# A change to a kernel

A Trainium2 kernel in raw Bass. Each change is traced through the code before it is run; then its result is given, and at the end why.

## The inputs

From the reference program:

~~~python
kernel_name = 'mk_perceiver_d2_seqx_r8_a295b5'
~~~

The reference program's inputs, by name, type and shape:

~~~text
x: float32 [16, 64, 512]
ctx_4096: float32 [16, 1601, 512]
L0_xattn_Wq: float32 [512, 512]
L0_xattn_Wk: float32 [512, 128]
L0_xattn_Wv: float32 [512, 128]
L0_xattn_Wo: float32 [512, 512]
L0_attn_A_log: float32 [512, 16]
L0_attn_D: float32 [512]
L0_attn_x_proj_w: float32 [48, 512]
L0_attn_dt_proj_w: float32 [512, 16]
L0_attn_dt_proj_b: float32 [512]
L0_ffn_w_gate: float32 [256, 512]
L0_ffn_s_wgate: float32 [256]
L0_ffn_w_up: float32 [256, 512]
L0_ffn_s_wup: float32 [256]
L0_ffn_w_down: float32 [512, 256]
L0_ffn_s_wdown: float32 [512]
L0_ffn_inv_gate: float32 [512]
L0_ffn_inv_up: float32 [512]
L0_ffn_inv_inter: float32 [256]
L1_xattn_Wq: float32 [1536, 512]
L1_xattn_Wk: float32 [384, 512]
L1_xattn_Wv: float32 [384, 512]
L1_xattn_Wo: float32 [512, 1536]
L1_attn_W_in: float32 [2048, 512]
L1_attn_conv_w: float32 [1024, 4]
L1_attn_conv_b: float32 [1024]
L1_attn_Wx: float32 [64, 1024]
L1_attn_dt_ln_w: float32 [32]
L1_attn_b_ln_w: float32 [16]
L1_attn_c_ln_w: float32 [16]
L1_attn_Wdt: float32 [1024, 32]
L1_attn_dt_bias: float32 [1024]
L1_attn_A: float32 [1024, 16]
L1_attn_D_param: float32 [1024]
L1_attn_W_out: float32 [512, 1024]
L1_ffn_W_base: float32 [512, 512]
L1_ffn_b_base: float32 [512]
L1_ffn_W_gate: float32 [8, 512]
L1_ffn_W_thr: float32 [512]
L1_ffn_b_thr: float32 [1]
L1_ffn_A_w: float32 [8, 16, 512]
L1_ffn_B_w: float32 [8, 512, 16]
~~~

## The kernel

This version passes the check below. Parts that the changes do not touch are left out, as marked.

~~~python
from contextlib import ExitStack
import concourse.bass as bass
from concourse import mybir
F32 = mybir.dt.float32
BF16 = mybir.dt.bfloat16
F32R = mybir.dt.float32r
ALU = mybir.AluOpType
ACT = mybir.ActivationFunctionType
AX_X = mybir.AxisListType.X
P = 128
B, S, D = 16, 64, 512
CTX = 1601
NPAIR = B // 2
# ... lines 14 to 100 left out
class TileNorm:
# ... lines 102 to 115 left out
    def power(self, pool, t):
        pool.wait_ge(self.ve_ready, t + 1)
        self.nc.gpsimd.tensor_tensor(self.rstd[:, t:t + 1], self.ve[:, t:t + 1], self.consts["minus_half"], ALU.pow
                                     ).then_inc(self.rstd_ready, 1)
# ... lines 120 to 125 left out
    def transposes(self, pe, t):
        pe.wait_ge(self.xn_ready, t + 1)
        for c in range(DC):
            last = self.nc.tensor.transpose(self.bank(t)[:, P * c:P * c + P], self.xn[:, t % 2, P * c:P * c + P],
                                            self.consts["ident"][:, :])
        last.then_inc(self.t_full, 1)
    def out(self, act, t):
        act.wait_ge(self.t_full, t + 1)
        self.nc.scalar.activation(self.XnT[:, :, bass.ts(t, P)], self.bank(t).rearrange("p (c n) -> p c n", c=DC),
                                  ACT.Copy).then_inc(self.t_out, 1)
# ... lines 136 to 291 left out
def project_out(nc, consts, tag, X, o_scratch, rec_scratch, Wo, heads, hd):
    G = 4
    QT = 256
    with ExitStack() as stack:
        r = Region(nc, stack, tag)
        wo = r.sb("wo", [P, G, D])
        oT = r.sb("oT", [P, G, TOK])
        on = r.sb("on", [P, G, TOK])
        rec = r.sb("rec", [heads, G, TOK])
# ... lines 301 to 307 left out
        with nc.Block() as block:
# ... lines 309 to 324 left out
            def _(dve):
# ... lines 326 to 328 left out
                for t in range(NPAIR):
                    dve.wait_ge(o_in[t * P // QT], 16 * heads)
                    dve.wait_ge(spread, t + 1)
                    nc.vector.tensor_tensor(on[:, :, bass.ts(t, P)], oT[:, :, bass.ts(t, P)],
                                            psR[:, t % 2, :].rearrange("p (g t) -> p g t", g=G), ALU.mult
# ... lines 334 to 339 left out
            def _(pe):
# ... lines 341 to 350 left out
                for t in range(NPAIR):
# ... lines 352 to 354 left out
                    for g in range(G):
                        last = nc.tensor.matmul(ps[:, t % 4, :], on[:, g, bass.ts(t, P)], wo[:, g, :],
                                                start=(g == 0), stop=(g == G - 1))
# ... lines 358 to 361 left out
def l0_attention(nc, consts, X, x_rows, ctx_in, Wq, Wk, Wv, Wo, k_scratch, q_scratch, o_scratch, den_scratch):
    H, G, HD = 8, 4, 16
    HQ = G * S
# ... lines 365 to 370 left out
    NC = len(CH)
# ... lines 372 to 382 left out
    def projection(j, g, k):
        for c in range(NC if j + 1 < B else 0):
            if g == 0:
                first, count = K_STEPS[c]
                if first <= k < first + count:
                    n = len(PASSES) // count
                    return ("K", j + 1, c), range(n * (k - first), n * (k - first) + n)
# ... lines 390 to 395 left out
    with ExitStack() as stack:
# ... lines 397 to 445 left out
        def step_body(first):
# ... lines 447 to 449 left out
            def nth_y(key):
                kind, b, c = key
                if first:
                    return c if kind == "K" else NC + 2 * c + "VT".index(kind)
                return 3 * NC * (b - 1) + (c if kind == "K" else NC + 2 * c + "VT".index(kind))
# ... lines 455 to 462 left out
            def reload(sp, m):
                b, c = split_of(m + 2)
                if b < B:
                    k0, w = CH[c]
                    sp.wait_ge(lo_ready, m + 1)
                    sp.dma_start(land[:, c % 2, :, 0:w], ctx_in[b, :, :, k0:k0 + w]).then_inc(landed[c % 2], 16)
            def stack_k(sp, b, c):
                k0, w = CH[c]
                n = nth_k(b, c)
                sp.wait_ge(k_split, n + 1)
                if n >= NC:
                    sp.wait_ge(k_stacked[c], 64 * (n // NC))
                sp.dma_start(k_scratch[:, :, k0:k0 + w].rearrange("j p n -> p j n"),
                             Khl[:, c % 2, :, 0:w].bitcast(F32)).then_inc(k_out, 16)
                sp.wait_ge(k_out, 16 * (n + 1))
                for o in range(2):
                    for row, count in ((0, MROW), (MROW + 2, HD)):
                        at = slice(64 * o + row, 64 * o + row + count)
                        sp.dma_start(Kst[b % 2][at, :, k0:k0 + w].bitcast(F32), k_rows[o, 0:count, :, k0:k0 + w]
                                     ).then_inc(k_stacked[c], 16)
# ... lines 483 to 492 left out
            def split_k(pool, link, b, c):
                n, w = nth_k(b, c), CH[c][1]
                pool.wait_ge(y_free, nth_y(("K", b, c)) + 1)
                if n >= 2:
                    pool.wait_ge(k_out, 16 * (n - 1))
                hi, lo = (Khl[:, c % 2, part, 0:w] for part in range(2))
                link(nc.gpsimd.tensor_copy(hi, Kf[:, c % 2, 0:w]))
                nc.gpsimd.tensor_tensor(lo, Kf[:, c % 2, 0:w], hi.bitcast(F32), ALU.subtract).then_inc(k_split, 1)
            def drain(act, key):
                kind, b, c = key
                w = CH[c][1]
                act.wait_ge(y_full, nth_y(key) + 1)
                if kind == "K":
                    n = nth_k(b, c)
                    if n >= 2:
                        act.wait_ge(k_split, n - 1)
                    to, src = Kf[:, c % 2, 0:w], psY[:, 0:w]
                elif kind == "V":
                    to, src = VT[:, c % 2, 0:w], psY[:, 0:w]
                else:
                    t0, nt = TILES[c]
                    to = V[b % 2][:, t0:t0 + nt, :, 0:HD]
                    src = psY[:, 0:P * nt].rearrange("p (j h d) -> p j h d", j=nt, h=H)
                nc.scalar.activation(to, src, ACT.Copy).then_inc(y_free, 1)
            def read_maxima(dve, link, b, g, between=None):
                for u in range(NU):
                    if between and u == 4:
                        between()
                    x, w = nth_x(b, g, u), CH[u // 4][1]
                    dve.wait_ge(x_full, x + 1)
                    nc.vector.tensor_reduce(mxc[:, u % 4, :, u // 4], psX[:, x % 2, :, 0:w], axis=AX_X, op=ALU.max
                                            ).then_inc(x_free, 1)
                dve.wait_ge(x_free, nth_x(b, g, NU))
                link(nc.vector.tensor_reduce(nm[:, :, :], mxc[:, :, :, :], axis=AX_X, op=ALU.max, negate=True))
                part = [mpz[:, :, MROW + n:P:64] for n in range(2)]
                link(nc.vector.tensor_copy(part[0], nm[:, :, :]))
                nc.vector.tensor_tensor(part[1], nm[:, :, :], part[0].bitcast(F32), ALU.subtract).then_inc(mp_ready, 1)
                x = nth_x(b, g, NU)
                dve.wait_ge(x_full, x + 1)
                for o in range(2):
                    row = 64 * o + MROW
                    ins = nc.vector.tensor_copy(Qst[b % 2][row:row + 2, 2 * g:2 * g + 2, :],
                                                psX[row:row + 2, x % 2, 0, :].rearrange("p (h q) -> p h q", h=2))
                ins.then_inc(x_free, 1)
            def maximum(pe, b, g, u):
                x, c4, pair, qt = nth_x(b, g, u), u // 4, 2 * g + u % 4 // 2, u % 2
                k0, w = CH[c4]
                w += w % 2
                if x >= 2:
                    pe.wait_ge(x_free, x - 1)
                if g == 0 and u % 4 == 0:
                    pe.wait_ge(k_stacked[c4], 64 * (nth_k(b, c4) // NC + 1))
                    if c4 == 0:
                        pe.wait_ge(q_arrived[b % 2], 16 * Q_DMAS * (1 if first else (b + 1) // 2))
                        if b < 2:
                            pe.wait_ge(ones_in, 32)
                            pe.wait_ge(made, 1)
                for o in range(2):
                    rows = slice(64 * o, 64 * o + ROWS)
                    last = nc.tensor.matmul(psX[:, x % 2, o, 0:w], Qst[b % 2][rows, pair, P * qt:P * qt + P],
                                            Kst[b % 2][rows, pair, k0:k0 + w], start=True, stop=True)
                last.then_inc(x_full, 1)
            def max_rows(pe, b, g):
                x = nth_x(b, g, NU)
                pe.wait_ge(x_free, x - 1)
                pe.wait_ge(mp_ready, x // NX + 1)
                for n in range(4):
                    last = nc.tensor.matmul(psX[:, x % 2, 0, bass.ts(n, P)], mpz[:, n, :], identr[:, :],
                                            start=True, stop=True)
                last.then_inc(x_full, 1)
            def project(pe, key, passes):
                kind, b, c4 = key
                if kind == "T" or passes[0] == 0:
                    if nth_y(key):
                        pe.wait_ge(y_free, nth_y(key))
                if kind == "T":
                    for t in range(TILES[c4][1]):
                        last = nc.tensor.transpose(psY[:, bass.ts(t, P)], VT[:, c4 % 2, bass.ts(t, P)],
                                                   consts["ident"][:, :])
                    last.then_inc(y_full, 1)
                    return
                k0, w = CH[c4]
                w += w % 2
                if passes[0] == 0:
                    split_done(pe, b, c4)
                weights = wkp if kind == "K" else wvp
                for n in passes:
                    c, a, a2 = PASSES[n]
                    last = nc.tensor.matmul(psY[:, 0:w], weights[a][:, c, :], ctx_p[a2][:, c, k0:k0 + w],
                                            start=(n == 0), stop=(n == len(PASSES) - 1))
                if n == len(PASSES) - 1:
                    last.then_inc(y_full, 1)
            def high_of_context(act, c):
                k0, w = CH[c]
                act.wait_ge(landed[c % 2], 16 * (c // 2 + 1))
                nc.scalar.activation(ctx_p[0][:, :, k0:k0 + w], land[:, c % 2, :, 0:w], ACT.Copy).then_inc(hi_split, 1)
            def rest_of_context(pool, c):
                k0, w = CH[c]
                pool.wait_ge(hi_split, c + 1)
                nc.gpsimd.tensor_tensor(ctx_p[1][:, :, k0:k0 + w], land[:, c % 2, :, 0:w],
                                        ctx_p[0][:, :, k0:k0 + w].bitcast(F32), ALU.subtract).then_inc(lo_ready, 1)
            def first_batch():
                with nc.Block() as block:
                    @block.sync
                    def _(sp):
# ... lines 598 to 608 stand in the diff
                                sp.dma_start(q_scratch[part, :, b], parts[part][:, b]
                                             ).then_inc(q_first if b.start == 0 else q_rest, 16)
                            if b.start == 0:
                                sp.wait_ge(q_first, 32)
                                queries(sp, 0)
                        for m in range(NC, 2 * NC):
                            reload(sp, m)
                        sp.wait_ge(q_rest, 32)
                        for p in range(2):
                            sp.wait_ge(landed[p], 16 * (NSPLIT // 2 + 1))
                    @block.gpsimd
                    def _(pool):
# ... lines 621 to 654 stand in the diff
                    @block.vector
                    def _(dve):
                        link = Chain(dve, dch)
                        def split_weights(n, hi, lo):
                            raw = VT[:, n, :].rearrange("p (c n) -> p c n", c=DC)
                            link(nc.vector.tensor_copy(hi[:, :, :], raw))
                            nc.vector.tensor_tensor(lo[:, :, :], raw, hi[:, :, :].bitcast(F32), ALU.subtract
                                                    ).then_inc(w_split, 1)
                        dve.wait_ge(wk_loaded, 16)
                        split_weights(0, *wkp)
                        for half in range(2):
                            dve.wait_ge(x_in[half], 16)
                            for t in range(4 * half, 4 * half + 4):
                                norm.statistics(dve, t)
                                if t % 4:
                                    norm.normalise(dve, t - 1)
                            norm.normalise(dve, 4 * half + 3)
                        dve.wait_ge(wv_loaded, 16)
                        split_weights(1, *wvp)
                        for n in range(2 * G):
                            half, g = divmod(n, G)
                            dve.wait_ge(hi_out, n + 1)
                            at = slice(B // 2 * half, B // 2 * half + B // 2)
                            nc.vector.tensor_tensor(Qlo[:, at, g, :], psQ[:, n % 3, :].rearrange("p (b t) -> p b t", t=S),
                                                    Qhi[:, at, g, :].bitcast(F32), ALU.subtract).then_inc(lo_out, 1)
                        read_maxima(dve, link, 0, 0)
                    @block.tensor
                    def _(pe):
                        def transposes(half):
                            for t in range(4 * half, 4 * half + 4):
                                if t >= 4:
                                    pe.wait_ge(norm.t_out, t - 3)
                                norm.transposes(pe, t)
                        def queries_of(n):
                            half, g = divmod(n, G)
                            if n == 0:
                                pe.wait_ge(wq_loaded, 16)
                            pe.wait_ge(norm.t_out, 4 * half + 4)
                            if n >= 3:
                                pe.wait_ge(lo_out, n - 2)
                            for c in range(DC):
                                last = nc.tensor.matmul(psQ[:, n % 3, :], wq[:, c, bass.ts(g, P)],
                                                        XnT[:, c, bass.ts(half, 512)], start=(c == 0),
                                                        stop=(c == DC - 1))
# ... lines 699 to 710 stand in the diff
                            project(pe, ("V", 0, c), range(len(PASSES)))
                            project(pe, ("T", 0, c), None)
                        pe.wait_ge(norm.t_out, NPAIR)
                        for u in range(NU):
                            maximum(pe, 0, 0, u)
                        max_rows(pe, 0, 0)
                r.restart()
            def all_batches():
                N = STEPS * B
                with nc.Block() as block:
                    @block.sync
                    def _(sp):
                        def save(s):
                            sp.wait_ge(o_copied, s + 1)
                            sp.dma_start(o_scratch[s % 2, :, :, bass.ts(s // 2, S)],
                                         OT[:, s % 2, :].rearrange("p (g t) -> p g t", t=S)).then_inc(o_out[s % 2], 16)
                            if s:
                                save_reciprocals(s - 1)
                        def save_reciprocals(s):
                            sp.wait_ge(inverted, s + 1)
                            sp.dma_start(den_scratch[HG * (s % 2):HG * (s % 2) + HG, :, bass.ts(s // 2, S)],
                                         RT[HD:P:32, s % 2, :].rearrange("p (g t) -> p g t", t=S)
                                         ).then_inc(rec_out[s % 2], 16)
                        sp.wait_ge(made, 1)
                        rows_of_ones(sp, 1)
                        for j in range(B):
                            if j > 0:
                                sp.wait_ge(e_full, STEPS * j)
                            if j + 1 < B:
                                queries(sp, j + 1)
                                for c in range(NC):
                                    stack_k(sp, j + 1, c)
                                    if c == 0 and j > 0:
                                        save(2 * j - 1)
                                    if c == 1 and j > 0:
                                        reload(sp, NC * j - 1)
                            else:
                                save(2 * j - 1)
                            save(2 * j)
                            for c in range(NC - 1):
                                reload(sp, NC * j + c)
                        save(2 * B - 1)
                        save_reciprocals(2 * B - 1)
                        for p in range(2):
                            sp.wait_ge(o_out[p], 16 * B)
                            sp.wait_ge(rec_out[p], 16 * B)
                    @block.gpsimd
                    def _(pool):
                        link = Chain(pool, pch)
                        link(nc.gpsimd.memset(V[1][:, :, :, HD:HD + 1], 1.0))
                        nc.gpsimd.memset(Kst[1][:, :, CTX:CTXP].bitcast(F32), 0.0).then_inc(made, 1)
                        for j in range(B - 1):
                            for c in range(NC):
                                split_k(pool, link, j + 1, c)
                            for c in range(NC if j + 2 < B else 0):
                                split_context(pool, link, NC * j + c)
                    @block.scalar
                    def _(act):
                        def sums_out(s):
                            act.wait_ge(probs_used, KT * (s + 1))
                            if s >= 2:
                                act.wait_ge(o_out[s % 2], 16 * (s // 2))
                                act.wait_ge(inverted, s - 1)
                            nc.scalar.activation(OT[:, s % 2, :], psO[:, 0:HQ], ACT.Copy).then_inc(o_copied, 1)
                        for n in range(N):
                            s, k = divmod(n, KT)
                            if k:
                                done, passes = projection(s // 2, s % 2, k - 1)
                                if done and (passes is None or passes[-1] == len(PASSES) - 1):
                                    drain(act, done)
                            if s and k == 1:
                                sums_out(s - 1)
                            if n >= NPR:
                                act.wait_ge(probs_used, n - NPR + 1)
                            act.wait_ge(e_full, n + 1)
                            nc.scalar.activation(probs[0:KW[k], n % NPR, :, :].rearrange("p h q -> p (h q)"),
                                                 psE[0:KW[k], :], ACT.Exp, scale=HD ** -0.5).then_inc(e_free, 1)
                        sums_out(2 * B - 1)
                    @block.vector
                    def _(dve):
# ... lines 791 to 854 left out
        with ExitStack() as inner:
# ... lines 856 to 879 left out
            Qhi = q.sb("Qhi", [P, B, G, S], F32R)
            Qlo = q.sb("Qlo", [P, B, G, S], F32R)
# ... lines 882 to 884 left out
            norm = TileNorm(nc, q, consts, X, XnT, lambda t: psX[:, t % 4 // 2, t % 2, :])
# ... lines 886 to 1023 left out
        link = Chain(pool, self.chain)
# ... lines 1025 to 1031 left out
def l0_ffn(nc, consts, X, W):
# ... lines 1033 to 1035 left out
    with ExitStack() as stack:
# ... lines 1037 to 1060 left out
        with nc.Block() as block:
# ... lines 1062 to 1134 left out
            def _(pool):
                pool.wait_ge(W.loaded, 48)
                def power(t):
                    pool.wait_ge(ve_ready, t + 1)
                    nc.gpsimd.tensor_tensor(rstd[:, t:t + 1], ve[:, t:t + 1], consts["minus_half"], ALU.pow
                                            ).then_inc(rstd_ready, 1)
                power(0)
                for t in range(T):
                    if t + 1 < T:
                        power(t + 1)
# ... lines 1145 to 1192 left out
                def transposes(t):
                    pe.wait_ge(clipped, t + 1)
                    for g in range(2):
                        if t:
                            pe.wait_ge(qT_out, 2 * (t - 1) + g + 1)
                        for c in range(DC):
                            last = nc.tensor.transpose(psT[:, g, bass.ts(c, P)], xs[:, t % 3, g, bass.ts(c, P)],
                                                       consts["ident"][:, :])
                        last.then_inc(t_full, 1)
# ... lines 1202 to 1243 left out
def l1_attention(nc, consts, X, ctx_in, Wq, Wk, Wv, Wo, q_scratch, o_scratch, x_scratch, xn_scratch):
    H, G, HD, T = 4, 4, 96, 3
    M = T * G
# ... lines 1247 to 1251 left out
    NQ = G * S
# ... lines 1253 to 1255 left out
    NC = len(CH)
# ... lines 1257 to 1264 left out
    def keys_of(j, c):
        return [("K", j, c, t) for t in range(T)]
# ... lines 1267 to 1283 left out
    with ExitStack() as stack:
# ... lines 1285 to 1370 left out
        def keys_out(dve, link, j, c, t):
            n = nth_y[("K", j, c, t)]
# ... lines 1373 to 1397 left out
        def place(pe, key):
            n = nth_y[key]
            if n >= 2:
                kind, *which = Y[n - 2]
                if kind == "K":
# ... lines 1403 to 1411 left out
        def keys(pe, j, c, t):
            to = place(pe, ("K", j, c, t))
# ... lines 1414 to 1585 left out
        with nc.Block() as block:
# ... lines 1587 to 1667 left out
            def _(dve):
# ... lines 1669 to 1685 left out
                def normalise(j):
# ... lines 1687 to 1690 left out
                    nc.vector.tensor_tensor(OT[:, :, j % 2, :].rearrange("p (t g) q -> p t g q", t=T),
                                            psO[:, 0:T, :].rearrange("p t (g q) -> p t g q", g=G),
                                            recip[:, :].rearrange("p (g q) -> p g q", g=G).unsqueeze(1)
                                            .broadcast_to([P, T, G, S]), ALU.mult).then_inc(normed, 1)
# ... lines 1695 to 1862 left out
def l1_mamba(nc, consts, X, a, bc_scratch):
# ... lines 1864 to 1869 left out
    with ExitStack() as stack:
# ... lines 1871 to 1878 left out
        with ExitStack() as inner:
# ... lines 1880 to 1894 left out
            with nc.Block() as block:
# ... lines 1896 to 1909 left out
                def _(act):
                    def drain(c):
                        act.wait_ge(full, 2 * c + 1)
                        if c >= 2:
                            act.wait_ge(convd, c - 1)
                        nc.scalar.activation(up[:, c % 2, :, KC - 1:PADDED],
                                             ps[:, 2 * c % 4, :].rearrange("p (b t) -> p b t", b=B), ACT.Copy
                                             ).then_inc(emptied["u"], 1)
# ... lines 1918 to 1929 left out
                    for c in range(C):
                        drain(c)
# ... lines 1932 to 2225 left out
def program(nc, a, out):
    with ExitStack() as stack:
        r = Region(nc, stack, "all")
        X = r.sb("X", [P, NPAIR, D])
# ... lines 2230 to 2307 left out
~~~

## The check

Each version is built for the chip and then run in the instruction-level simulator with its race detector on. The run must end, and the outputs must be finite and agree with the reference within bounds. A version can fail by a data race, a semaphore race, a deadlock, NaN or inf, wrong values, a read of memory that it has not written, or a refusal by the build. The simulator fills memory that was never written with NaN and refuses most reads of bytes that still belong to an earlier tile.

## Change 1, to the kernel above

~~~diff
--- before.py
+++ after.py
@@ -598,11 +598,10 @@
                         sp.wait_ge(ones_made, 1)
                         sp.wait_ge(made, 1)
                         rows_of_ones(sp, 0)
-                        for m in range(NC):
-                            reload(sp, m)
+                        for c in range(NC):
+                            reload(sp, c)
+                            stack_k(sp, 0, c)
                         parts = [part[:, :, :, :].rearrange("p b g t -> p b (g t)").bitcast(F32) for part in (Qhi, Qlo)]
-                        for c in range(NC):
-                            stack_k(sp, 0, c)
                         for b, units in ((slice(0, 1), G), (slice(1, B), 2 * G)):
                             for part, ready in ((0, hi_out), (1, lo_out)):
                                 sp.wait_ge(ready, units)
@@ -621,34 +620,39 @@
                         link = Chain(pool, pch)
                         for c in range(NC):
                             rest_of_context(pool, c)
-                            if c < 1:
-                                continue
-                            split_k(pool, link, 0, c - 1)
-                            for t in range(4 * (c - 1), 4 * c if c < NC - 1 else 0):
-                                norm.power(pool, t)
-                        split_k(pool, link, 0, NC - 1)
+                            if c == 0:
+                                for t in range(4):
+                                    norm.power(pool, t)
+                            split_k(pool, link, 0, c)
+                            if c == 0:
+                                for t in range(4, NPAIR):
+                                    norm.power(pool, t)
                         for c in range(NC):
                             split_context(pool, link, NC + c)
                     @block.scalar
                     def _(act):
-                        high_of_context(act, 0)
-                        high_of_context(act, 1)
-                        drain(act, ("K", 0, 0))
-                        high_of_context(act, 2)
-                        drain(act, ("K", 0, 1))
-                        for t in range(4):
-                            norm.out(act, t)
-                        high_of_context(act, 3)
-                        drain(act, ("K", 0, 2))
-                        for t in range(4, NPAIR):
-                            norm.out(act, t)
-                        drain(act, ("K", 0, 3))
-                        for n in range(2 * G):
+                        def high_queries(n):
                             half, g = divmod(n, G)
                             act.wait_ge(q_full, n + 1)
                             nc.scalar.activation(Qhi[:, B // 2 * half:B // 2 * half + B // 2, g, :],
                                                  psQ[:, n % 3, :].rearrange("p (b t) -> p b t", t=S), ACT.Copy
                                                  ).then_inc(hi_out, 1)
+                        high_of_context(act, 0)
+                        drain(act, ("K", 0, 0))
+                        for t in range(NPAIR):
+                            norm.out(act, t)
+                        high_of_context(act, 1)
+                        drain(act, ("K", 0, 1))
+                        high_of_context(act, 2)
+                        high_queries(0)
+                        high_queries(1)
+                        drain(act, ("K", 0, 2))
+                        high_of_context(act, 3)
+                        high_queries(2)
+                        high_queries(3)
+                        drain(act, ("K", 0, 3))
+                        for n in range(G, 2 * G):
+                            high_queries(n)
                         for c in range(NC):
                             drain(act, ("V", 0, c))
                             drain(act, ("T", 0, c))
@@ -699,12 +703,16 @@
                             last.then_inc(q_full, 1)
                         pe.wait_ge(w_split, 1)
                         project(pe, ("K", 0, 0), range(len(PASSES)))
+                        transposes(0)
+                        transposes(1)
                         project(pe, ("K", 0, 1), range(len(PASSES)))
-                        transposes(0)
+                        queries_of(0)
+                        queries_of(1)
                         project(pe, ("K", 0, 2), range(len(PASSES)))
-                        transposes(1)
+                        queries_of(2)
+                        queries_of(3)
                         project(pe, ("K", 0, 3), range(len(PASSES)))
-                        for n in range(2 * G):
+                        for n in range(G, 2 * G):
                             queries_of(n)
                         pe.wait_ge(w_split, 2)
                         for c in range(NC):
~~~

### Trace

1. The diff, in order.
 - SP, `first_batch`: the two loops `reload(sp, m)` and `stack_k(sp, 0, c)` become one alternating loop. It touches `land`, `landed`, `k_scratch`, `k_out`, `Kst` and `k_stacked`.
 - Pool: `rest_of_context(c)` is followed by `split_k(c)` instead of `split_k(c - 1)`. `power(0..3)` comes before `split_k(0)` and `power(4..7)` after it.
 - ACT: `high_queries(n)` is a function. The new order is H0, dK0, out 0..7, H1, dK1, H2, hq0, hq1, dK2, H3, hq2, hq3, dK3, hq4..7.
 - PE: K0, transposes 0..7, K1, q0, q1, K2, q2, q3, K3, q4..7.

2. Does PE start? K0 waits `w_split` 1, the first DVE work after `wk_loaded`. `nth_y` of K0 is 0, so no `y_free` wait applies. `split_done(pe, 0, 0)` is left out; chunk 0 is produced by H0 and `rest_of_context(0)`, both first on their queues. K0 raises `y_full` to 1, and dK0 raises `y_free` to 1.

3. Could K0 read columns that H1 has not yet written, now that H1 comes later? The operand is `ctx_p[a2][:, c, k0:k0 + w]` after `w += w % 2`, which crosses into the next chunk only if `w` is odd. `VT[:, c % 2, 0:w]` is transposed in `TILES[c][1]` blocks of 128 into `V[b % 2][:, t0:t0 + nt]`, so a non-final chunk must be a whole number of 128-column tiles. Only the last chunk can take the odd width of 1601. `CH` itself is left out, but the printed tiling supports no crossing.

4. Do the eight transposes close before K1? Pool runs rest0 and then power 0..3, waiting `ve_ready` 1..4 from DVE statistics 0..3. None of these needs PE. DVE normalises 0..3, and PE transposes them on `xn_ready`. Pool's `split_k(0)` waits `y_free` 1, which dK0 gives before any `norm.out`. Power 4..7 follow, feeding normalise 4..7. PE transpose 4 waits `t_out` 1, transpose 7 waits `t_out` 4; ACT is in its out loop right after dK0. All eight complete without H1.

5. Are the transpose banks safe? `bank(t)` is `psX[:, t % 4 // 2, t % 2, :]`: t=4 reuses the bank of t=0, and `t_out >= t - 3` is 1 there. At t=7 the wait is 4, the drain of t=3. K uses `psY` and queries use `psQ`, under other names. The PE wait `norm.t_out, NPAIR` still stands before the maxima that use `psX`.

6. K1 round. ACT runs H1 (`landed[1]` 16). Pool, after power 7, runs rest1. PE K1 waits `y_free` 1 and chunk 1. dK1 waits `y_full` 2, and as n=1 it has no `k_split` wait. Pool `split_k(1)` waits `y_free` 2, which dK1 supplies. H2 waits `landed[0]` 32; `reload(0)` needs only `lo_ready` 1 and is issued before `stack_k(0, 0)`. This round completes.

7. Does SP now block a load that ACT needs? `stack_k(0, 0)` waits `k_split` 1 and then `k_out` 16, neither of which needs H2 or H3. `reload(1)` waits `lo_ready` 2 and loads split 3. H3 waits for it at `landed[1]` 32. `stack_k(0, 1)` needs `k_split` 2 from step 6. `reload(2)` waits `lo_ready` 3, which comes from H2 and Pool rest2, placed after `split_k(1)`. `stack_k(0, 2)` needs `k_split` 3; `reload(3)` needs `lo_ready` 4; `stack_k(0, 3)` needs `k_split` 4. Each is supplied from an earlier position, shown next.

8. K2 and queries. q0 and q1 wait `wq_loaded` and `t_out` 4, already 8. hq0 and hq1 wait `q_full` 1 and 2. K2 waits `y_free` 2 and chunk 2. dK2 (n=2) waits `k_split` 1. `split_k(2)` waits `y_free` 3 and `k_out` 16, given by `stack_k(0, 0)`. q3 waits `lo_out` 1: DVE, after normalise 7 and the `wv` split, waits `hi_out` 1, given by hq0. The loading of `wv` is left out and nothing printed ties it to a later K.

9. K3. H3 comes before hq2; hq2 and hq3 wait `q_full` 3 and 4, which PE issues before K3. Pool rest3 follows `split_k(2)`. dK3 waits `y_full` 4 and `k_split` 2. `split_k(3)` waits `k_out` 32, from `stack_k(0, 1)`, which SP reaches after `reload(1)`. q4 waits `lo_out` 2, q7 waits 5; hq4..7 follow dK3 and DVE follows them. No cycle appears.

10. Buffer reuse. `Kf` slot 0 is rewritten by dK2 only after `k_split` 1, which fires on the `lo` subtraction, the last reader. `Khl` slot 0 is rewritten after `k_out` 16, slot 1 after 32. `land` slot 0 is overwritten by `reload(0)` after `lo_ready` 1, and rest0 itself waited `hi_split` 1, so both readers have finished. `psY` is rewritten only after `y_free`. `psQ[:, 0]` at q3 waits `lo_out` 1, whose DVE read waited `hi_out` 1, covering ACT's read too.

11. Semaphores shared by DMAs. The Trainium skill's DMA page warns that two DMAs in flight on one semaphore can fill each other's count. `reload(2)` adds to `landed[0]` only after `lo_ready` 3, hence after `landed[0]` reached 32 for H2. `reload(3)` follows `lo_ready` 4 and so H3's 32. `k_out` is waited in full inside each `stack_k`. `k_stacked[c]` is read only as the total of 64. No partial total is mistaken for a finished one.

12. The tail. After the stacks, SP waits `hi_out` 4 and `lo_out` 4, then 8 of each, all produced before the V work. Then `reload(NC)` waits `lo_ready` 5 from `split_context(4)`, whose data `reload(2)` loaded. `split_context` is left out, but its order after `split_k(3)` is the old one. `Qhi` and `Qlo` are separate allocations, so earlier writes of them collide with nothing printed. The V and T order and `nth_y` are the same, K being 0..3 still.

13. The pool chain: `power` is unlinked and sits between complete `split_k` calls. It touches `rstd`, `ve` and its own semaphores, which meet no `Khl` byte. `rstd_ready` still counts t in order.

14. Weighing: the riskiest access is the alternating SP queue feeding H3. It closes because `stack_k(0, 0)`, which depends on K0, dK0 and `split_k(0)`, needs neither H2 nor H3, with `sp.wait_ge(k_split, n + 1)` at 1. The remaining doubt lies in left-out helpers such as `split_done` and the `wv` load. The forecast is a pass with the new interleaving.

Verdict before the run: it passes the check (chance of passing: 87 in 100).

### Result

The version passed the check. It also gave the right result on a Trainium2 chip.

## Why change 1 passed

A near version deadlocked:

~~~text
DeadlockException: Deadlock detected!
simulate(): machine quiescent with 44 timeline(s) still parked — deadlock:
  core 0 I-114: parked on SemWait { wait: SyncWait { sync_type: semaphore, id: 112, ant_name: Some("A_ctx_split"), wait_mode: sem_ge_imm, wait_value: Some(4), wait_reg: None }, receive_overhead_ns: 0 }
  core 0 I-205: parked on SemWait { wait: SyncWait { sync_type: semaphore, id: 114, ant_name: Some("A_k_out"), wait_mode: sem_ge_imm, wait_value: Some(16), wait_reg: None }, receive_overhead_ns: 35 }
[cut]
~~~

From that version to this one:

~~~diff
--- before.py
+++ after.py
@@ -599,9 +599,8 @@
                         sp.wait_ge(made, 1)
                         rows_of_ones(sp, 0)
-                        for m in range(NC):
-                            reload(sp, m)
+                        for c in range(NC):
+                            reload(sp, c)
+                            stack_k(sp, 0, c)
                         parts = [part[:, :, :, :].rearrange("p b g t -> p b (g t)").bitcast(F32) for part in (Qhi, Qlo)]
-                        for c in range(NC):
-                            stack_k(sp, 0, c)
                         for b, units in ((slice(0, 1), G), (slice(1, B), 2 * G)):
                             for part, ready in ((0, hi_out), (1, lo_out)):
~~~

The easiest place to break is the loop between SP and Pool. In the new Pool order `rest_of_context(pool, 3)` comes after `split_k(pool, link, 0, 2)`, and that call, with n = 2, waits `k_out` for 16 * (2 - 1) = 16. Only `stack_k(sp, 0, 0)` gives the first 16. SP's `reload(sp, 3)` waits `lo_ready` 4, which `rest_of_context(pool, 3)` supplies.

The near version issued `reload` 0 to 3 before any `stack_k`. SP stood at `lo_ready` 4, Pool at `k_out` 16, and each needed the other. The message shows a wait for 16 on `A_k_out`, which fits Pool, and one for 4 on `A_ctx_split`, likely SP's `lo_ready`; the message names neither engine.

The line that prevents it is `stack_k(sp, 0, c)` directly after `reload(sp, c)`. Of the four reloads, only `reload(sp, 0)` then stands before `stack_k(sp, 0, 0)`, and `stack_k(sp, 0, 1)` gives `k_out` 32 for `split_k` 3 before `reload(sp, 2)`. The kernel before change 1 kept all reloads first safely, because its Pool ran `rest_of_context(pool, 3)` before `split_k(pool, link, 0, 2)`. The rule comes from the code: each queue stops at its own waits in program order.

The trace in hindsight. The forecast was right. Steps 7 to 9 decided it: they put `stack_k(0, 0)` before the later reloads, gave `split_k(2)` its `k_out` 16 and noted that rest3 follows `split_k(2)`. The trace never named the cycle that all reloads first would make.

Step 13 is false in "sits between complete `split_k` calls": power 0..3 run before `split_k(0)`, and only 4..7 follow it. Step 11 is false in "read only as the total of 64": the code waits for multiples, `64 * (nth_k(b, c4) // NC + 1)`, and 64 holds for batch 0.

Steps 2, 3, 8 and 12 rested on left-out `split_done`, `CH`, the `wv` load and `split_context`. The passing run settles that these cause no failure under the check.

To carry over. When a change moves a producer on one queue behind a wait, as `rest_of_context(pool, 3)` behind the `k_out` wait of `split_k`, check that the other queue issues the DMA that satisfies this wait before it waits for that producer.
